# A change to a kernel

A Trainium2 kernel in raw Bass. Each change is traced through the code before it is run; then its result is given, and at the end why.

## The inputs

From the reference program:

~~~python
kernel_name = 'mk_adj_preln_d2_adj_r2_510ff8'
_drawn_inputs = setup_inputs
def setup_inputs(seed: int=0):
    np.random.seed(seed)
    _w = jnp.asarray
    def _rec_inputs():
        import jax
        import jax.numpy as jnp
        _gk = jax.random.key(seed)
        x = -0.000929 + 1 * jax.random.normal(jax.random.fold_in(_gk, 1), (4096, 128), jnp.float32)
        _a = jax.random.bernoulli(jax.random.fold_in(_gk, 2), 0.00390625, (4096, 4096))
        _a = jnp.logical_or(_a, jnp.eye(4096, dtype=bool))
        _af = _a.astype(jnp.float32)
        _af = _af * jax.random.uniform(jax.random.fold_in(_gk, 3), (4096, 4096), jnp.float32, 0.05, 1)
        adj = _af
        return (x, adj)
    x, adj = _rec_inputs()
    def _L0_gnn_setup():
        import jax, jax.numpy as jnp
        import numpy as np
        N = 4096
        H = 128
        key = jax.random.key(seed)
        k_x, k_A, k_W = jax.random.split(key, 3)
        x = jax.random.normal(k_x, (N, H), dtype=jnp.float32)
        A = jax.random.uniform(k_A, (N, N), dtype=jnp.float32)
        alpha = jnp.array([0.5], dtype=jnp.float32)
        bound = 1.0 / np.sqrt(H)
        W = jax.random.uniform(k_W, (H, H), dtype=jnp.float32, minval=-bound, maxval=bound)
        b = jnp.zeros((H,), dtype=jnp.float32)
        t = jnp.zeros((1,), dtype=jnp.float32)
        return {'t': t, 'x': x, 'A': A, 'alpha': alpha, 'W': W, 'b': b}
    _L0_gnn_all = _L0_gnn_setup()
    _L0_gnn_in = {k: v for k, v in _L0_gnn_all.items() if k in ('t', 'alpha', 'W', 'b')}
    del _L0_gnn_all
    def _L1_gnn_setup():
        import jax, jax.numpy as jnp
        import numpy as np
        def _lap_mul(A, x):
            d = 1.0 / jnp.sqrt(jnp.sum(A, axis=-1))
            return d[:, None] * (A @ (d[:, None] * x))
        key = jax.random.key(seed)
        k1, k2, k3, k4, k5, k6 = jax.random.split(key, 6)
        N, D_IN, D_OUT = (2048, 128, 128)
        x = jax.random.normal(k1, (N, D_IN), dtype=jnp.float32)
        A = jax.random.uniform(k2, (N, N), dtype=jnp.float32)
        s1 = 1.0 / np.sqrt(D_IN)
        W1 = jax.random.uniform(k3, (D_IN, D_OUT), minval=-s1, maxval=s1, dtype=jnp.float32)
        b1 = jax.random.uniform(k4, (D_OUT,), minval=-s1, maxval=s1, dtype=jnp.float32)
        W2 = jax.random.uniform(k5, (D_IN, D_OUT), minval=-s1, maxval=s1, dtype=jnp.float32)
        b2 = jax.random.uniform(k6, (D_OUT,), minval=-s1, maxval=s1, dtype=jnp.float32)
        return {'x': x, 'A': A, 'W1': W1, 'b1': b1, 'W2': W2, 'b2': b2, 'sigma': 1, 'k': 4}
    _L1_gnn_all = _L1_gnn_setup()
    _L1_gnn_in = {k: v for k, v in _L1_gnn_all.items() if k in ('W1', 'b1', 'W2', 'b2')}
    del _L1_gnn_all
    return {'x': x, 'adj': adj, 'L0_gnn_t': _L0_gnn_in['t'], 'L0_gnn_alpha': _L0_gnn_in['alpha'], 'L0_gnn_W': _L0_gnn_in['W'], 'L0_gnn_b': _L0_gnn_in['b'], 'L1_gnn_W1': _L1_gnn_in['W1'], 'L1_gnn_b1': _L1_gnn_in['b1'], 'L1_gnn_W2': _L1_gnn_in['W2'], 'L1_gnn_b2': _L1_gnn_in['b2']}
def setup_inputs(seed=0):
    import zlib
    import numpy as np
    out = dict(_drawn_inputs(seed))
    spreads = {'L0_gnn_b': (0.0, 0.1)}
    factors = {'L1_gnn_b1': 2.767}
    for name, (base, spread) in spreads.items():
        noise = np.random.default_rng([zlib.crc32(name.encode()), seed]).standard_normal(out[name].shape)
        drawn = base * np.exp(spread * noise) if base else spread * noise
        out[name] = jnp.asarray(drawn.astype(out[name].dtype))
    for name, factor in factors.items():
        out[name] = (out[name] * factor).astype(out[name].dtype)
    return out
~~~

## The kernel

This version passes the check below. Parts that the changes do not touch are left out, as marked.

~~~python
from contextlib import ExitStack
import concourse.bass as bass
from concourse import mybir
F32 = mybir.dt.float32
F32R = mybir.dt.float32r
U32 = mybir.dt.uint32
ALU = mybir.AluOpType
ACT = mybir.ActivationFunctionType
AX = mybir.AxisListType
P = 128
CHUNK = 512
K = CHUNK // P
SLOTS = 4
NEAR = 4
# ... lines 15 to 17 left out
LEAK = 0.1
DMA = 16
def graph_layers(nc, x_d, at_d, alpha_d, wt_d, b_d, w1_d, b1_d, w2_d, b2_d, ident_d, out_d, u_d):
    N, H = x_d.shape
    TILES = N // P
    CHUNKS = N // CHUNK
    GROUPS = TILES // K
    LAPS = GROUPS // SLOTS
    SWEEP = CHUNKS * GROUPS
    PAIRS = CHUNKS // 2
    assert H == P and CHUNKS % 2 == 0 and GROUPS == LAPS * SLOTS and PAIRS * 2 == 8
    x_tiles = x_d.rearrange("(t p) f -> p t f", p=P)
    out_tiles = out_d.rearrange("(t p) f -> p t f", p=P)
    u_tiles = u_d.rearrange("(t p) f -> p t f", p=P)
    with ExitStack() as ctx:
        def sb(name, shape, dt=F32):
            return ctx.enter_context(nc.sbuf_tensor(name, shape, dt))
        def sem(name):
# ... lines 36 to 45 stand in the diff
        b_row = sb("b_row", [P, P])
        b1_row = sb("b1_row", [P, P])
# ... lines 48 to 57 left out
        d_col = sb("d_col", [P, TILES])
        d2_col = sb("d2_col", [P, TILES])
# ... lines 60 to 63 left out
        pow_out = sb("pow_out", [P, 2, K])
# ... lines 65 to 68 left out
        prod_t = sb("prod_t", [P, CHUNK])
        deg_part = sb("deg_part", [P, CHUNK])
        work = sb("work", [P, K, P])
# ... lines 72 to 77 stand in the diff
        top8 = sb("top8", [P, K, TOP])
        idx8 = sb("idx8", [P, K, TOP], U32)
        dist_in = sb("dist_in", [P, K, NEAR])
        dist = sb("dist", [P, K, NEAR])
        sim_sum = sb("sim_sum", [P, K])
# ... lines 83 to 105 stand in the diff
        ps_q = psum[:, BANK_Q, :]
        x_in = sem("x_in")
        small_in = [sem(f"small_in{i}") for i in range(8)]
# ... lines 109 to 114 stand in the diff
        rstd_ready = sem("rstd_ready")
        h_norm = sem("h_norm")
# ... lines 117 to 131 stand in the diff
        zt_split = sem("zt_split")
        z_done = sem("z_done")
        q_psum = sem("q_psum")
        q_split = sem("q_split")
        q_done = sem("q_done")
        z_staged = sem("z_staged")
        pair_ready = sem("pair_ready")
        pair_free = sem("pair_free")
        row_ready = sem("row_ready")
        row_free = sem("row_free")
        dist_wanted = sem("dist_wanted")
        dist_ready = sem("dist_ready")
# ... lines 144 to 149 stand in the diff
        near_ready = sem("near_ready")
        stored = [sem(f"stored{s}") for s in range(2)]
# ... lines 152 to 157 stand in the diff
            return t[:, bass.ds(i, 1)] if not isinstance(i, int) else t[:, i:i + 1]
        def cols(t, c):
            return t[:, bass.ds(c * CHUNK, CHUNK)] if not isinstance(c, int) else t[:, c * CHUNK:(c + 1) * CHUNK]
        def over_features(v):
            return v.unsqueeze(2).to_broadcast([P, K, P])
        def over_tiles(v):
            return v.unsqueeze(1).to_broadcast([P, K, P])
        def wait_apart(eng, what, value):
            eng.wait_ge(what, value)
# ... lines 167 to 195 stand in the diff
                pe.wait_ge(h_ready, g + 1)
                if g >= 2:
                    pe.wait_ge(ht_ready, g - 1)
                for k in range(K):
                    last = nc.tensor.transpose(psum[:, BANK_T + g % 2, k * P:(k + 1) * P], feat_a[:, g * K + k, :], ident[:, :])
                last.then_inc(ht_psum, 1)
            def stream(sweep, c, par, feat, between):
                first = isinstance(c, int) and c == 0
# ... lines 204 to 219 stand in the diff
            def weights(n, rhs):
                pe.wait_ge(w_used, n + 1)
                for k in range(K):
                    last = nc.tensor.matmul(ps_w[:, k, :], prod_t[:, k * P:(k + 1) * P], rhs[:, :], start=True, stop=True)
                return last
            def finish1(c, g):
                if g == 1:
                    pe.wait_ge(y1_ready, c + 1)
                    weights(c, wt)
                    for k in range(K):
# ... lines 230 to 236 stand in the diff
                    pe.wait_ge(z_ready, c + 1)
                    pe.wait_ge(z_done, c + 1)
                    for k in range(K):
                        last = nc.tensor.transpose(ps_t[:, k * P:(k + 1) * P], norm[:, k, :], ident[:, :])
                    last.then_inc(zt_psum, 1)
                if g == 5:
# ... lines 243 to 276 stand in the diff
                        pe.wait_ge(pair_free, (i * K + k) * PAIRS + (q + 1))
                        parts = ((pick[:, :], z_norm), (z_hi_now[:, k, :], z_hi), (z_hi_now[:, k, :], z_lo),
# ... lines 279 to 291 stand in the diff
                                          (b_row, b_d), (b1_row, b1_d), (b2_row, b2_d))):
                act.dma_start(to[:, :], of).then_inc(small_in[i], DMA)
            free_at_first(act, h1_ready, sq_ready)
            for par in range(2):
                act.sem_inc(stored[par], DMA)
            def h_of(g):
                act.wait_ge(h_norm, g + 1)
                nc.scalar.activation(feat_a[:, g * K:(g + 1) * K, :], h1[:, g * K:(g + 1) * K, :], ACT.Relu).then_inc(h_ready, 1)
            def ht_of(g):
                act.wait_ge(ht_psum, g + 1)
                nc.scalar.activation(cols(h_t, g), psum[:, BANK_T + g % 2, :], ACT.Copy, scale=beta[:, 0:1]).then_inc(ht_ready, 1)
            for g in range(GROUPS):
                h_of(g)
                if g >= 1:
                    ht_of(g - 1)
            ht_of(GROUPS - 1)
            with act.Fori(0, CHUNKS) as c:
# ... lines 309 to 340 stand in the diff
            def rows_of(i, before):
                for k in range(K):
                    act.wait_ge(row_free, i * K + (k + 1))
                    for half_row in range(2):
# ... lines 345 to 351 stand in the diff
                        last = nc.scalar.activation(part, part, ACT.Copy, scale=-1.0)
                    last.then_inc(row_ready, 1)
                    if k == 1 and before:
                        similarities(i - 1, False)
            rows_of(0, False)
# ... lines 357 to 373 stand in the diff
            dve.drain()
            for t in range(TILES):
                nc.vector.bn_aggr(mean_var[:, t, :], stats[:, t, :])
            dve.drain()
            nc.vector.tensor_scalar(var_eps[:, :], mean_var[:, :, 1], LN_EPS, None, ALU.add).then_inc(var_ready, 1)
            dve.wait_ge(small_in[0], DMA)
            nc.vector.tensor_scalar(beta[:, :], alpha[:, :], -1.0, 1.0, ALU.mult, ALU.add)
            dve.wait_ge(rstd_ready, 1)
            for t in range(TILES):
                last = nc.vector.tensor_scalar(h1[:, t, :], x_sb[:, t, :], mean_var[:, t, 0:1], rstd0[:, t:t + 1],
                                               ALU.subtract, ALU.mult)
                if t % K == K - 1:
                    last.then_inc(h_norm, 1)
            def row_sums(c, g):
                dve.drain()
# ... lines 389 to 404 left out
            def finish1_a(c):
                dve.wait_ge(w_ready, c + 1)
                nc.vector.tensor_copy(tiles(deg, c), ps_deg)
                nc.vector.tensor_copy(pow_in[:, 1, :], ps_deg)
                nc.vector.tensor_scalar(out_deg[:, :], ps_deg, alpha[:, 0:1], beta[:, 0:1], ALU.mult, ALU.add)
                dve.drain()
                nc.vector.tensor_scalar(deg_zero[:, :], out_deg[:, :], 0.0, None, ALU.is_equal)
                dve.drain()
                nc.vector.tensor_tensor(deg_safe[:, :], out_deg[:, :], deg_zero[:, :], ALU.add)
                dve.drain()
                nc.vector.reciprocal(inv_deg[:, :], deg_safe[:, :])
                nc.vector.tensor_scalar(deg_zero[:, :], deg_zero[:, :], -1.0, 1.0, ALU.mult, ALU.add)
                dve.drain()
                nc.vector.tensor_tensor(inv_deg[:, :], inv_deg[:, :], deg_zero[:, :], ALU.mult)
                dve.drain()
                nc.vector.tensor_tensor(work[:, :, :], ps_w, over_features(inv_deg[:, :]), ALU.mult).then_inc(w_used, 1)
                dve.drain()
                nc.vector.tensor_tensor(work[:, :, :], work[:, :, :], over_tiles(b_row[:, :]), ALU.add)
                dve.drain()
                nc.vector.scalar_tensor_tensor(out=tiles(x_sb, c), in0=work[:, :, :], scalar=0.0, in1=tiles(x_sb, c),
                                               op0=ALU.max, op1=ALU.add)
                dve.drain()
                for k in range(K):
                    nc.vector.bn_stats(stats[:, k, :], tile_at(x_sb, c * K + k)[:, 0])
                dve.drain()
                for k in range(K):
                    nc.vector.bn_aggr(mean_var[:, k, :], stats[:, k, :])
                dve.drain()
                dve.wait_ge(h1_ready, c + 1)
                nc.vector.tensor_scalar(pow_in[:, 0, :], mean_var[:, 0:K, 1], LN_EPS, None, ALU.add).then_inc(pow_wanted, 1)
            def finish1_b(c):
                dve.wait_ge(pow_ready, c + 1)
                for k in range(K):
# ... lines 438 to 443 stand in the diff
                    mix(before, par)
                for g in range(GROUPS):
                    row_sums(c, g)
                    if before is not None and g == 1:
# ... lines 448 to 453 stand in the diff
            with dve.Fori(0, CHUNKS // 2 - 1) as i:
                sums_of(i * 2 + 1, i * 2, 0)
                sums_of(i * 2 + 2, i * 2 + 1, 1)
            sums_of(CHUNKS - 1, CHUNKS - 2, 0)
# ... lines 458 to 482 stand in the diff
                for k in range(K):
                    wait_apart(dve, row_ready, i * K + (k + 1))
                    nc.vector.max(top8[:, k, :], rows[:, k % 2, :])
                    dve.drain()
                    nc.vector.max_index(idx8[:, k, :], top8[:, k, :], rows[:, k % 2, :]).then_inc(row_free, 1)
                    if k == 2 and before:
                        degrees(i - 1)
                dve.drain()
                nc.vector.tensor_copy(tiles(near, i), idx8[:, :, 0:NEAR])
                nc.vector.tensor_scalar(dist_in[:, :, :], top8[:, :, 0:NEAR], -1.0, SIM_EPS, ALU.mult, ALU.add).then_inc(dist_wanted, 1)
            def degrees(i):
                dve.wait_ge(sim_ready, i + 1)
                nc.vector.tensor_reduce(sim_sum[:, :], tiles(sim, i), AX.X, ALU.add)
                dve.drain()
                nc.vector.tensor_tensor(sim_deg[:, :], sim_sum[:, :], tiles(deg, i), ALU.add).then_inc(deg2_wanted, 1)
            search(0, False)
            with dve.Fori(1, GROUPS) as i:
                search(i, True)
# ... lines 501 to 509 stand in the diff
                        row = gathered[:, par, k * NEAR + j, :]
                        if j == 0:
                            last = nc.vector.tensor_scalar(near_sum[:, k, :], row, s, None, ALU.mult)
                        else:
                            last = nc.vector.scalar_tensor_tensor(out=near_sum[:, k, :], in0=row, scalar=s, in1=near_sum[:, k, :],
                                                                  op0=ALU.mult, op1=ALU.add)
# ... lines 516 to 547 stand in the diff
            nc.gpsimd.memset(pick[P // 2:P // 2 + 1, :].bitcast(F32), 1.0)
            pool.drain()
# ... lines 550 to 552 left out
            with pool.Fori(0, CHUNKS) as c:
                pool.wait_ge(pow_wanted, c + 1)
                nc.gpsimd.tensor_tensor(pow_out[:, :, :], pow_in[:, :, :],
                                        neg_half[:, 0:2 * K].rearrange("p (a k) -> p a k", a=2), ALU.pow).then_inc(pow_ready, 1)
            def stage(i, k):
# ... lines 558 to 582 stand in the diff
                    wait_apart(pool, idx_ready, i * 2 + (par + 1))
                    for m in range(K * NEAR):
                        nc.gpsimd.indirect_dma_start(
                            out=gathered[:, par, m, :], out_offset=None, in_=u_d,
                            in_offset=bass.IndirectOffsetOnAxis(ap=idx_now[:, par, m:m + 1], axis=0)).then_inc(rows_in[par], DMA)
# ... lines 588 to 612 left out
~~~

## The check

Each version is built for the chip and then run in the instruction-level simulator with its race detector on. The run must end, and the outputs must be finite and agree with the reference within bounds. A version can fail by a data race, a semaphore race, a deadlock, NaN or inf, wrong values, a read of memory that it has not written, or a refusal by the build. The simulator fills memory that was never written with NaN and refuses most reads of bytes that still belong to an earlier tile.

## Change 1, to the kernel above

~~~diff
--- before.py
+++ after.py
@@ -36,10 +36,10 @@
             return ctx.enter_context(nc.semaphore(name))
         x_sb = sb("x_sb", [P, TILES, P])
         h1 = sb("h1", [P, TILES, P])
-        feat_a = sb("feat_a", [P, TILES, P])
         ring = sb("ring", [P, SLOTS, K, CHUNK])
         ident = sb("ident", [P, P])
         ones = sb("ones", [P, P])
+        zeros = sb("zeros", [P, CHUNK])
         wt = sb("wt", [P, P])
         w1 = sb("w1", [P, P])
         w2 = sb("w2", [P, P])
@@ -72,6 +72,7 @@
         norm = sb("norm", [P, K, P])
         square = sb("square", [P, K, P])
         z_sq_t = sb("z_sq_t", [P, CHUNK])
+        feat_now = sb("feat_now", [P, K, P])
         z_hi_now = sb("z_hi_now", [P, K, P], F32R)
         z_lo_now = sb("z_lo_now", [P, K, P], F32R)
         pick = sb("pick", [P, P], F32R)
@@ -83,23 +84,29 @@
         sim_deg = sb("sim_deg", [P, K])
         idx_now = sb("idx_now", [P, 2, K * NEAR], U32)
         KB = 1024
-        arena = sb("arena", [P, 80 * KB // 4])
-        arena_at = nc.sbuf_base - 80 * KB
+        arena = sb("arena", [P, 112 * KB // 4])
+        arena_at = nc.sbuf_base - 112 * KB
         def region(name, offset, shape, dt=F32):
-            return nc.alloc_sbuf_tensor_at(name, shape, dt, offset=arena_at + offset)
-        feat_b = region("feat_b", 0, [P, TILES, P])
-        h_t = region("h_t", 16 * KB, [P, N])
+            return nc.alloc_sbuf_tensor_at(name, shape, dt, offset=arena_at + offset * KB)
+        h_t = region("h_t", 32, [P, N])
+        acc = region("acc", 48, [P, K, CHUNK])
+        feat_a = region("feat_a", 64, [P, TILES, P])
+        feat_b = [region(f"feat_b_{x}", o, [P, TILES, P], F32R) for x, o in (("hi", 0), ("lo", 16))]
+        a_parts2 = [region(f"a2_{x}", o, [P, 2, K, CHUNK], F32R) for x, o in (("hi", 80), ("lo", 96))]
+        z_hi = region("z_hi", 32, [P, N], F32R)
+        z_lo = region("z_lo", 48, [P, N], F32R)
+        z_norm = region("z_norm", 64, [P, N], F32R)
         rows = region("rows", 0, [P, 2, N])
-        z_hi = region("z_hi", 32 * KB, [P, N], F32R)
-        z_lo = region("z_lo", 48 * KB, [P, N], F32R)
-        acc = region("acc", 64 * KB, [P, K, CHUNK])
-        z_norm = region("z_norm", 64 * KB, [P, N], F32R)
-        gathered = region("gathered", 32 * KB, [P, 2, K * NEAR, P])
-        near_sum = region("near_sum", 48 * KB, [P, K, P])
-        x1_b2 = region("x1_b2", 50 * KB, [P, K, P])
-        out_sb = region("out_sb", 52 * KB, [P, 2, K, P])
+        feat_c = [region(f"feat_c_{x}", o, [P, TILES, P], F32R) for x, o in (("hi", 80), ("lo", 96))]
+        a_parts3 = [region(f"a3_{x}", o, [P, 2, K, CHUNK], F32R) for x, o in (("hi", 0), ("lo", 16))]
+        gathered = region("gathered", 32, [P, 2, K * NEAR, P])
+        y_all = region("y_all", 48, [P, N])
+        near_sum = region("near_sum", 64, [P, K, P])
+        x1_b2 = region("x1_b2", 66, [P, K, P])
+        out_sb = region("out_sb", 68, [P, 2, K, P])
         psum = ctx.enter_context(nc.psum_tensor("psum", [P, 8, CHUNK], F32))
         BANK_W, BANK_DEG, BANK_T, BANK_Q = 2, 3, 4, 5
+        BANK_PAIRS = 4
         ps_w = psum[:, BANK_W, :].rearrange("p (k f) -> p k f", k=K)
         ps_deg = psum[:, BANK_DEG, 0:K]
         ps_t = psum[:, BANK_T, :]
@@ -109,6 +116,9 @@
         load_done = [sem(f"load_done{s}") for s in range(SLOTS)]
         pe_groups = sem("pe_groups")
         dve_groups = sem("dve_groups")
+        hi_ready = sem("hi_ready")
+        tile_in = [sem(f"tile_in{k}") for k in range(K)]
+        tile_used = sem("tile_used")
         unread = sem("unread")
         consts = sem("consts")
         var_ready = sem("var_ready")
@@ -117,15 +127,18 @@
         h_ready = sem("h_ready")
         ht_psum = sem("ht_psum")
         ht_ready = sem("ht_ready")
-        prod_ready = sem("prod_ready")
         y1_ready = sem("y1_ready")
         y_ready = sem("y_ready")
+        y_kept = sem("y_kept")
+        near_psum = sem("near_psum")
+        y3_ready = sem("y3_ready")
         w_ready = sem("w_ready")
         w_used = sem("w_used")
         pow_wanted = sem("pow_wanted")
         pow_ready = sem("pow_ready")
         norm_ready = sem("norm_ready")
         h1_ready = sem("h1_ready")
+        feat_b_ready = sem("feat_b_ready")
         z_ready = sem("z_ready")
         sq_ready = sem("sq_ready")
         zt_psum = sem("zt_psum")
@@ -144,6 +157,7 @@
         sim_ready = sem("sim_ready")
         deg2_wanted = sem("deg2_wanted")
         feat_ready = sem("feat_ready")
+        feat_c_ready = sem("feat_c_ready")
         u_stored = sem("u_stored")
         idx_ready = sem("idx_ready")
         rows_in = [sem(f"rows_in{s}") for s in range(2)]
@@ -152,6 +166,8 @@
         def free_at_first(eng, *whats):
             for what in whats:
                 eng.sem_inc(what, 1)
+        EARLY = 2
+        at_tiles = at_d.rearrange("c g p (k n) -> g k p c n", k=K)
         def tiles(t, c):
             return t[:, bass.ds(c * K, K)] if not isinstance(c, int) else t[:, c * K:(c + 1) * K]
         def tile_at(t, i):
@@ -167,29 +183,50 @@
             eng.sem_inc(unread, 1)
         def tiles_of(d, c):
             return tiles(d, c)
+        def early_tile(k):
+            return ring[:, SLOTS // 2 + k // 2, (k % 2) * EARLY:(k % 2 + 1) * EARLY, :]
+        def arrived(eng, sweep, c, g):
+            before = sweep * CHUNKS * LAPS - (EARLY * LAPS if sweep == 2 else 0)
+            eng.wait_ge(load_done[g % SLOTS], (c * LAPS + (g // SLOTS + 1 + before)) * DMA)
+        def split_count(sweep, c, g):
+            return c * GROUPS + (g + 1 + ((sweep - 1) * SWEEP - (EARLY * GROUPS if sweep == 2 else 0)))
         block = ctx.enter_context(nc.Block())
         @block.sync
         def _(sp):
             for g in range(GROUPS):
                 sp.dma_start(x_sb[:, g * K:(g + 1) * K, :], x_tiles[:, g * K:(g + 1) * K, :]).then_inc(x_in, DMA)
             def load(sweep, c, g):
-                n = c * GROUPS + g + sweep * SWEEP
-                if sweep or not isinstance(c, int) or n >= SLOTS:
+                n = c * GROUPS + g + (sweep * SWEEP - (EARLY * GROUPS if sweep == 2 else 0))
+                if sweep == 0 and (not isinstance(n, int) or n >= SLOTS):
                     sp.wait_ge(pe_groups, n - SLOTS + 1)
-                    if sweep == 0:
-                        sp.wait_ge(dve_groups, n - SLOTS + 1)
-                    elif sweep == 1 and isinstance(c, int):
-                        sp.wait_ge(dve_groups, min(SWEEP, n - SLOTS + 1))
+                if sweep == 1 and isinstance(n, int) and n - SLOTS < SWEEP:
+                    sp.wait_ge(pe_groups, n - SLOTS + 1)
+                if not isinstance(n, int) or n >= SLOTS:
+                    sp.wait_ge(dve_groups, n - SLOTS + 1)
                 sp.dma_start(ring[:, g % SLOTS].rearrange("p k n -> p (k n)"),
                              at_d[c, g]).then_inc(load_done[g % SLOTS], DMA)
-            for sweep in range(3):
+            for sweep in range(2):
                 for g in range(GROUPS):
                     load(sweep, 0, g)
                 with sp.Fori(1, CHUNKS) as c:
                     for g in range(GROUPS):
                         load(sweep, c, g)
-        def arrived(eng, sweep, c, g):
-            eng.wait_ge(load_done[g % SLOTS], (c * LAPS + g // SLOTS + 1 + sweep * CHUNKS * LAPS) * DMA)
+            def load_tiles(i, first):
+                for k in range(K):
+                    if not first:
+                        sp.wait_ge(tile_used, i * K + k + 1 - K)
+                    sp.dma_start(early_tile(k), at_tiles[i, k][:, 0:EARLY, :]).then_inc(tile_in[k], DMA)
+            sp.wait_ge(dve_groups, 2 * SWEEP)
+            load_tiles(0, True)
+            with sp.Fori(1, GROUPS) as i:
+                load_tiles(i, False)
+            for g in range(GROUPS):
+                if g % SLOTS == SLOTS // 2 and g < SLOTS:
+                    sp.wait_ge(tile_used, TILES)
+                load(2, EARLY, g)
+            with sp.Fori(EARLY + 1, CHUNKS) as c:
+                for g in range(GROUPS):
+                    load(2, c, g)
         @block.tensor
         def _(pe):
             def transposes(g):
@@ -204,16 +241,31 @@
                 for g in range(GROUPS):
                     if sweep == 0 and first:
                         transposes(g)
-                    if sweep == 1 and first:
-                        pe.wait_ge(h1_ready, g + 2)
-                    if sweep == 2 and first:
-                        pe.wait_ge(feat_ready, g + 1)
                     arrived(pe, sweep, c, g)
                     for k in range(K):
                         t = g * K + k
                         last = nc.tensor.matmul(psum[:, par, :], feat[:, t, :], ring[:, g % SLOTS, k, :],
-                                                start=(t == 0), stop=(t == TILES - 1 and sweep < 2),
-                                                skip_group_check=(sweep == 2))
+                                                start=(t == 0), stop=(t == TILES - 1))
+                    last.then_inc(pe_groups, 1)
+                    if between is not None:
+                        between(g)
+            def stream_parts(sweep, c, par, feat, a_parts, between):
+                for g in range(GROUPS):
+                    if sweep == 1 and isinstance(c, int) and c == 0:
+                        pe.wait_ge(feat_b_ready, g + 2)
+                    if sweep == 2 and g == 0:
+                        pe.wait_ge(y_kept, c - 1)
+                    if sweep == 2 and isinstance(c, int) and c == EARLY:
+                        pe.wait_ge(feat_c_ready, g + 1)
+                    pe.wait_ge(hi_ready, split_count(sweep, c, g))
+                    for k in range(K):
+                        for m in range(2):
+                            nc.tensor.matmul(psum[:, par, :], feat[m][:, g * K + k, :], a_parts[0][:, g % 2, k, :],
+                                             start=(g == k == m == 0), stop=False)
+                    pe.wait_ge(dve_groups, split_count(sweep, c, g) + SWEEP)
+                    for k in range(K):
+                        last = nc.tensor.matmul(psum[:, par, :], feat[0][:, g * K + k, :], a_parts[1][:, g % 2, k, :],
+                                                start=False, stop=(g == GROUPS - 1 and k == K - 1))
                     last.then_inc(pe_groups, 1)
                     if between is not None:
                         between(g)
@@ -230,7 +282,7 @@
                         last = nc.tensor.matmul(ps_deg[:, k:k + 1], deg_part[:, k * P:(k + 1) * P], ones[:, 0:1], start=True, stop=True)
                     last.then_inc(w_ready, 1)
             def finish2(c, g):
-                if g == 1:
+                if g == 0:
                     pe.wait_ge(y_ready, c + 1)
                     weights(c + CHUNKS, w1).then_inc(w_ready, 1)
                 if g == 3:
@@ -243,34 +295,44 @@
                     pe.wait_ge(zt_split, c + 1)
                     pe.wait_ge(q_done, c + 1)
                     nc.tensor.matmul(ps_q, ones[:, :], z_sq_t[:, :], start=True, stop=True).then_inc(q_psum, 1)
-            def finish3(c, par, g):
-                if g == 4:
+            def finish3(c, g):
+                if g == 5:
                     pe.wait_ge(near_ready, c + 1)
-                    for k in range(K):
-                        last = nc.tensor.matmul(psum[:, par, k * P:(k + 1) * P], near_sum[:, k, :], ident[:, :],
-                                                start=False, stop=(k == K - 1), skip_group_check=True)
-                    last.then_inc(prod_ready, 1)
-                if g == 6:
-                    pe.wait_ge(y_ready, c + CHUNKS + 1)
+                    pe.wait_ge(y3_ready, c + 1)
+                    for k in range(K):
+                        last = nc.tensor.transpose(ps_t[:, k * P:(k + 1) * P], near_sum[:, k, :], ident[:, :])
+                    last.then_inc(near_psum, 1)
+                if g == 7:
+                    pe.wait_ge(y3_ready, c + 2)
                     weights(c + 2 * CHUNKS, w2).then_inc(w_ready, 1)
-            def run_sweep(sweep, feat, before, finish):
-                stream(sweep, 0, 0, feat, before)
-                with pe.Fori(0, CHUNKS // 2 - 1) as i:
-                    stream(sweep, i * 2 + 1, 1, feat, lambda g: finish(i * 2, 0, g))
-                    stream(sweep, i * 2 + 2, 0, feat, lambda g: finish(i * 2 + 1, 1, g))
-                stream(sweep, CHUNKS - 1, 1, feat, lambda g: finish(CHUNKS - 2, 0, g))
-            free_at_first(pe, zt_psum, q_psum, prod_ready)
+            free_at_first(pe, zt_psum, q_psum, near_psum)
+            def run_sweep(first, stream, before, finish):
+                stream(first, 0, before)
+                with pe.Fori(0, (CHUNKS - first) // 2 - 1) as i:
+                    for j in range(1, 3):
+                        stream(i * 2 + (first + j), j % 2, lambda g, c=i * 2 + (first + j), j=j: finish(c, g))
+                stream(CHUNKS - 1, 1, lambda g: finish(CHUNKS - 1, g))
             for i in range(1, 8):
                 pe.wait_ge(small_in[i], DMA)
             pe.wait_ge(consts, 1)
-            run_sweep(0, feat_a, None, lambda c, par, g: finish1(c, g))
-            run_sweep(1, feat_b, lambda g: finish1(CHUNKS - 1, g), lambda c, par, g: finish2(c, g))
+            run_sweep(0, lambda c, par, b: stream(0, c, par, feat_a, b), None, lambda c, g: finish1(c - 1, g))
+            run_sweep(0, lambda c, par, b: stream_parts(1, c, par, feat_b, a_parts2, b),
+                      lambda g: finish1(CHUNKS - 1, g), lambda c, g: finish2(c - 1, g))
             for g in range(GROUPS):
                 finish2(CHUNKS - 1, g)
             pe.wait_ge(z_done, CHUNKS + 1)
             pe.wait_ge(q_done, CHUNKS + 1)
             pe.wait_ge(w_used, 2 * CHUNKS + 1)
-            with pe.Fori(0, GROUPS) as i:
+            for b in range(EARLY):
+                nc.tensor.matmul(psum[:, b, :], zeros[:, 0:P], zeros[:, :], start=True, stop=False, skip_group_check=True)
+            def early(i, k):
+                pe.wait_ge(feat_ready, i + 1)
+                pe.wait_ge(tile_in[k], (i + 1) * DMA)
+                for b in range(EARLY):
+                    last = nc.tensor.matmul(psum[:, b, :], feat_now[:, k, :], early_tile(k)[:, b, :],
+                                            start=False, stop=False, skip_group_check=True)
+                last.then_inc(tile_used, 1)
+            def distances(i, lag):
                 for k in range(K):
                     pe.wait_ge(z_staged, i * K + (k + 1))
                     for q in range(PAIRS):
@@ -279,13 +341,25 @@
                                  (z_lo_now[:, k, :], z_hi))
                         for m, (lhs, rhs) in enumerate(parts):
                             for b in range(2):
-                                last = nc.tensor.matmul(psum[:, 2 * q + b, :], lhs, cols(rhs, 2 * q + b),
+                                last = nc.tensor.matmul(psum[:, BANK_PAIRS + 2 * (q % 2) + b, :], lhs, cols(rhs, 2 * q + b),
                                                         start=(m == 0), stop=(m == len(parts) - 1))
                         last.then_inc(pair_ready, 1)
-            pe.wait_ge(pair_free, (TILES + 1) * PAIRS)
-            run_sweep(2, feat_a, None, finish3)
-            for g in range(GROUPS):
-                finish3(CHUNKS - 1, 1, g)
+                    if lag:
+                        early(i - 2, k)
+            for i in range(2):
+                distances(i, False)
+            with pe.Fori(2, GROUPS) as i:
+                distances(i, True)
+            for i in range(GROUPS - 2, GROUPS):
+                for k in range(K):
+                    early(i, k)
+            pe.wait_ge(pair_free, TILES * PAIRS + 2)
+            pe.wait_ge(y_kept, EARLY)
+            run_sweep(EARLY, lambda c, par, b: stream_parts(2, c, par, feat_c, a_parts3, b),
+                      lambda g: finish3(0, g), lambda c, g: finish3(c - 2, g))
+            for c in range(CHUNKS - 2, CHUNKS):
+                for g in range(GROUPS):
+                    finish3(c, g)
         @block.scalar
         def _(act):
             for i, (to, of) in enumerate(((alpha, alpha_d), (ident, ident_d), (wt, wt_d), (w1, w1_d), (w2, w2_d),
@@ -309,32 +383,50 @@
                 act.wait_ge(norm_ready, c + 1)
                 nc.scalar.activation(tiles(h1, c), norm[:, :, :], ACT.Relu)
                 nc.scalar.activation(tiles(d_col, c), pow_out[:, 1, :], ACT.Copy)
-                for k in range(K):
-                    last = nc.scalar.activation(tile_at(feat_b, c * K + k)[:, 0], norm[:, k, :], ACT.Relu, scale=pow_out[:, 1, k:k + 1])
-                last.then_inc(h1_ready, 1)
-            def product(sweep, c, par, done, value):
-                act.wait_ge(done, value)
-                act.wait_ge(w_ready, c + sweep * CHUNKS)
-                nc.scalar.activation(prod_t[:, :], psum[:, par, :], ACT.Copy).then_inc(y_ready, 1)
-            with act.Fori(0, CHUNKS // 2) as i:
-                for par in range(2):
-                    c = i * 2 + par
-                    product(1, c, par, pe_groups, c * GROUPS + SWEEP + GROUPS)
+                act.wait_ge(feat_b_ready, c + 1)
+                for k in range(K):
+                    nc.scalar.activation(feat_now[:, k, :], norm[:, k, :], ACT.Relu, scale=pow_out[:, 1, k:k + 1])
+                act.drain()
+                nc.scalar.activation(tiles(feat_b[0], c), feat_now[:, :, :], ACT.Copy).then_inc(h1_ready, 1)
+            def upper(sweep, c, g, a_parts):
+                act.wait_ge(pe_groups, split_count(sweep, c, g) + (SWEEP - 2))
+                arrived(act, sweep, c, g)
+                nc.scalar.activation(a_parts[0][:, g % 2], ring[:, g % SLOTS], ACT.Copy).then_inc(hi_ready, 1)
+            def finish2(c, par, g):
+                if g == 1:
+                    act.wait_ge(pe_groups, c * GROUPS + (SWEEP + GROUPS))
+                    act.wait_ge(w_ready, c + CHUNKS)
+                    nc.scalar.activation(prod_t[:, :], psum[:, par, :], ACT.Copy).then_inc(y_ready, 1)
+                if g == 4:
                     act.drain()
                     wait_apart(act, z_ready, c + 1)
                     for k in range(K):
                         last = nc.scalar.activation(square[:, k, :], norm[:, k, :], ACT.Square,
                                                     accum_out=tile_at(sq_col, c * K + k))
                     last.then_inc(sq_ready, 1)
+                if g == 5:
                     act.wait_ge(zt_psum, c + 2)
                     act.wait_ge(q_psum, c + 1)
                     nc.scalar.activation(cols(z_hi, c), ps_t, ACT.Copy)
                     nc.scalar.activation(z_sq_t[:, :], ps_t, ACT.Square).then_inc(zt_split, 1)
+                if g == 7:
                     act.wait_ge(q_psum, c + 2)
                     nc.scalar.activation(cols(z_norm, c), ps_q, ACT.Copy, scale=-0.5).then_inc(q_split, 1)
+            def chunk2(c, before, par):
+                for g in range(GROUPS):
+                    upper(1, c, g, a_parts2)
+                    if before is not None:
+                        finish2(before, par, g)
+            chunk2(0, None, None)
+            with act.Fori(0, CHUNKS // 2 - 1) as i:
+                chunk2(i * 2 + 1, i * 2, 0)
+                chunk2(i * 2 + 2, i * 2 + 1, 1)
+            chunk2(CHUNKS - 1, CHUNKS - 2, 0)
+            for g in range(GROUPS):
+                finish2(CHUNKS - 1, 1, g)
             act.wait_ge(q_done, CHUNKS + 1)
             act.drain()
-            act.sem_inc(pair_free, PAIRS)
+            act.sem_inc(pair_free, 2)
             def similarities(i, last):
                 act.wait_ge(dist_ready, i + 1)
                 nc.scalar.activation(tiles(sim, i), dist[:, :, :], ACT.Exp, scale=-0.5).then_inc(sim_ready, 1)
@@ -345,7 +437,7 @@
                         for q in range(half_row * PAIRS // 2, (half_row + 1) * PAIRS // 2):
                             wait_apart(act, pair_ready, (i * K + k) * PAIRS + (q + 1))
                             nc.scalar.activation(rows[:, k % 2, q * 2 * CHUNK:(q + 1) * 2 * CHUNK],
-                                                 psum[:, 2 * q:2 * q + 2, :].rearrange("p b n -> p (b n)"),
+                                                 psum[:, BANK_PAIRS + 2 * (q % 2):BANK_PAIRS + 2 * (q % 2) + 2, :].rearrange("p b n -> p (b n)"),
                                                  ACT.Relu, scale=-2.0, bias=tile_at(sq_col, i * K + k)).then_inc(pair_free, 1)
                         act.drain()
                         part = rows[:, k % 2, half_row * N // 2:(half_row + 1) * N // 2]
@@ -357,17 +449,37 @@
             with act.Fori(1, GROUPS) as i:
                 rows_of(i, True)
             similarities(GROUPS - 1, True)
-            with act.Fori(0, CHUNKS // 2) as i:
-                for par in range(2):
-                    c = i * 2 + par
-                    product(2, c, par, prod_ready, c + 2)
-                    act.wait_ge(w_used, c + 2 * CHUNKS + 2)
-                    act.dma_start(tiles_of(out_tiles, c), out_sb[:, par]).then_inc(stored[par], DMA)
-            for par in range(2):
-                act.wait_ge(stored[par], (CHUNKS // 2 + 1) * DMA)
+            def keep(c, par):
+                nc.scalar.activation(cols(y_all, c), psum[:, par, :], ACT.Copy).then_inc(y_kept, 1)
+            def chunk3(c, before, store, slot):
+                for g in range(GROUPS):
+                    upper(2, c, g, a_parts3)
+                    if g == 1 and before is not None:
+                        act.wait_ge(pe_groups, split_count(2, c, g) + (SWEEP - 2))
+                        keep(c - 1, before)
+                    if g == 3 and store is not None:
+                        store_out(store, slot)
+            def store_out(c, slot):
+                act.wait_ge(w_used, c + (2 * CHUNKS + 2))
+                act.dma_start(tiles_of(out_tiles, c), out_sb[:, slot]).then_inc(stored[slot], DMA)
+            act.wait_ge(tile_used, TILES)
+            act.wait_ge(row_free, TILES + 2)
+            for b in range(EARLY):
+                keep(b, b)
+            chunk3(EARLY, None, None, None)
+            chunk3(EARLY + 1, 0, 0, 0)
+            with act.Fori(EARLY // 2 + 1, CHUNKS // 2) as i:
+                chunk3(i * 2, 1, i * 2 - 3, 1)
+                chunk3(i * 2 + 1, 0, i * 2 - 2, 0)
+            act.wait_ge(pe_groups, split_count(2, CHUNKS - 1, GROUPS - 1) + SWEEP)
+            keep(CHUNKS - 1, 1)
+            for c in range(CHUNKS - 3, CHUNKS):
+                store_out(c, c % 2)
+            for slot in range(2):
+                act.wait_ge(stored[slot], (CHUNKS // 2 + 1) * DMA)
         @block.vector
         def _(dve):
-            free_at_first(dve, w_used, z_done, q_done)
+            free_at_first(dve, w_used, z_done, q_done, y3_ready, feat_b_ready)
             dve.wait_ge(x_in, GROUPS * DMA)
             for t in range(TILES):
                 nc.vector.bn_stats(stats[:, t, :], x_sb[:, t, :])
@@ -438,6 +550,10 @@
                     last = nc.vector.tensor_scalar(norm[:, k, :], tile_at(x_sb, c * K + k)[:, 0], mean_var[:, k, 0:1],
                                                    pow_out[:, 0, k:k + 1], ALU.subtract, ALU.mult)
                 last.then_inc(norm_ready, 1)
+            def finish1_c(c):
+                dve.wait_ge(h1_ready, c + 2)
+                nc.vector.tensor_tensor(tiles(feat_b[1], c), feat_now[:, :, :], tiles(feat_b[0], c).bitcast(F32),
+                                        ALU.subtract).then_inc(feat_b_ready, 1)
             dve.wait_ge(small_in[5], DMA)
             def sums_of(c, before, par=None):
                 if before is not None:
@@ -448,6 +564,8 @@
                         finish1_a(before)
                     if before is not None and g == 2:
                         finish1_b(before)
+                    if before is not None and g == 4:
+                        finish1_c(before)
                 fold_sums()
             sums_of(0, None)
             dve.wait_ge(ht_ready, GROUPS)
@@ -458,25 +576,44 @@
             mix(CHUNKS - 1, 1)
             finish1_a(CHUNKS - 1)
             finish1_b(CHUNKS - 1)
+            finish1_c(CHUNKS - 1)
+            def lower(sweep, c, g, a_parts):
+                dve.wait_ge(hi_ready, split_count(sweep, c, g))
+                nc.vector.tensor_tensor(a_parts[1][:, g % 2], ring[:, g % SLOTS], a_parts[0][:, g % 2].bitcast(F32),
+                                        ALU.subtract).then_inc(dve_groups, 1)
+            def finish2(c, g):
+                if g == 2:
+                    dve.drain()
+                    dve.wait_ge(w_ready, c + (CHUNKS + 1))
+                    for k in range(K):
+                        last = nc.vector.scalar_tensor_tensor(out=work[:, k, :], in0=ps_w[:, k, :], scalar=tile_at(d_col, c * K + k),
+                                                              in1=b1_row[:, :], op0=ALU.mult, op1=ALU.add)
+                    last.then_inc(w_used, 1)
+                    dve.drain()
+                    dve.wait_ge(h1_ready, CHUNKS + 1)
+                    dve.wait_ge(zt_psum, c + 1)
+                    dve.wait_ge(sq_ready, c + 1)
+                    nc.vector.scalar_tensor_tensor(out=norm[:, :, :], in0=work[:, :, :], scalar=LEAK, in1=work[:, :, :],
+                                                   op0=ALU.mult, op1=ALU.max).then_inc(z_ready, 1)
+                if g == 6:
+                    dve.wait_ge(zt_split, c + 1)
+                    nc.vector.tensor_tensor(cols(z_lo, c), ps_t, cols(z_hi, c).bitcast(F32), ALU.subtract).then_inc(z_done, 1)
+                if g == 7:
+                    dve.wait_ge(q_split, c + 1)
+                    low = cols(z_norm, c)[P // 2:P]
+                    nc.vector.scalar_tensor_tensor(out=low, in0=ps_q[P // 2:P], scalar=-0.5, in1=low.bitcast(F32),
+                                                   op0=ALU.mult, op1=ALU.subtract).then_inc(q_done, 1)
+            def chunk2(c, before):
+                for g in range(GROUPS):
+                    lower(1, c, g, a_parts2)
+                    if before is not None:
+                        finish2(before, g)
             dve.wait_ge(small_in[6], DMA)
-            with dve.Fori(0, CHUNKS) as c:
-                dve.wait_ge(w_ready, c + CHUNKS + 1)
-                for k in range(K):
-                    last = nc.vector.scalar_tensor_tensor(out=work[:, k, :], in0=ps_w[:, k, :], scalar=tile_at(d_col, c * K + k),
-                                                          in1=b1_row[:, :], op0=ALU.mult, op1=ALU.add)
-                last.then_inc(w_used, 1)
-                dve.drain()
-                dve.wait_ge(h1_ready, CHUNKS + 1)
-                dve.wait_ge(zt_psum, c + 1)
-                dve.wait_ge(sq_ready, c + 1)
-                nc.vector.scalar_tensor_tensor(out=norm[:, :, :], in0=work[:, :, :], scalar=LEAK, in1=work[:, :, :],
-                                               op0=ALU.mult, op1=ALU.max).then_inc(z_ready, 1)
-                dve.wait_ge(zt_split, c + 1)
-                nc.vector.tensor_tensor(cols(z_lo, c), ps_t, cols(z_hi, c).bitcast(F32), ALU.subtract).then_inc(z_done, 1)
-                dve.wait_ge(q_split, c + 1)
-                lower = cols(z_norm, c)[P // 2:P]
-                nc.vector.scalar_tensor_tensor(out=lower, in0=ps_q[P // 2:P], scalar=-0.5, in1=lower.bitcast(F32),
-                                               op0=ALU.mult, op1=ALU.subtract).then_inc(q_done, 1)
+            chunk2(0, None)
+            with dve.Fori(1, CHUNKS) as c:
+                chunk2(c, c - 1)
+            for g in range(GROUPS):
+                finish2(CHUNKS - 1, g)
             dve.sem_inc(row_free, 2)
             def search(i, before):
                 dve.drain()
@@ -501,9 +638,9 @@
             degrees(GROUPS - 1)
             def lay_indices(c, par):
                 nc.vector.tensor_copy(idx_now[:, par, :].rearrange("p (k j) -> p k j", k=K), tiles(near, c)).then_inc(idx_ready, 1)
-            def near_sums(i, c, par):
-                dve.wait_ge(rows_in[par], (i + 1) * (K * NEAR * DMA))
-                dve.wait_ge(prod_ready, c + 1)
+            def near_sums(c, par, uses):
+                dve.wait_ge(rows_in[par], uses * (K * NEAR * DMA))
+                dve.wait_ge(near_psum, c + 1)
                 for j in range(NEAR):
                     for k in range(K):
                         s = tile_at(sim, c * K + k)[:, 0, j:j + 1]
@@ -516,32 +653,51 @@
                     if j < NEAR - 1:
                         dve.drain()
                 last.then_inc(near_ready, 1)
+            def product(c):
+                dve.wait_ge(y_kept, c + 1)
+                dve.wait_ge(w_ready, c + 2 * CHUNKS)
+                dve.wait_ge(near_psum, c + 2)
+                nc.vector.tensor_tensor(prod_t[:, :], ps_t, cols(y_all, c), ALU.add).then_inc(y3_ready, 1)
+            def outputs(c, par, uses):
+                dve.drain()
                 nc.vector.tensor_tensor(x1_b2[:, :, :], tiles(x_sb, c), over_tiles(b2_row[:, :]), ALU.add)
-            def outputs(i, c, par):
-                dve.drain()
-                dve.wait_ge(w_ready, c + 2 * CHUNKS + 1)
-                dve.wait_ge(stored[par], (i + 1) * DMA)
+                dve.drain()
+                dve.wait_ge(w_ready, c + (2 * CHUNKS + 1))
+                dve.wait_ge(stored[par], uses * DMA)
                 for k in range(K):
                     last = nc.vector.scalar_tensor_tensor(out=out_sb[:, par, k, :], in0=ps_w[:, k, :], scalar=tile_at(d2_col, c * K + k),
                                                           in1=x1_b2[:, k, :], op0=ALU.mult, op1=ALU.add)
                 last.then_inc(w_used, 1)
+            def chunk3(c, par, uses, out, out_uses):
+                for g in range(GROUPS):
+                    lower(2, c, g, a_parts3)
+                    if g == 1 and out is not None:
+                        outputs(out, 1 - par, out_uses)
+                    if g == 4:
+                        near_sums(c - EARLY, par, uses)
+                        lay_indices(c, par)
+                    if g == 6:
+                        product(c - EARLY)
             dve.wait_ge(small_in[7], DMA)
             dve.drain()
             for par in range(2):
                 lay_indices(par, par)
-            with dve.Fori(0, CHUNKS // 2 - 1) as i:
-                for par in range(2):
-                    near_sums(i, i * 2 + par, par)
-                    lay_indices(i * 2 + (par + 2), par)
-                    outputs(i, i * 2 + par, par)
-            for par in range(2):
-                near_sums(CHUNKS // 2 - 1, CHUNKS - 2 + par, par)
-                outputs(CHUNKS // 2 - 1, CHUNKS - 2 + par, par)
+            chunk3(EARLY, 0, 1, None, None)
+            chunk3(EARLY + 1, 1, 1, 0, 1)
+            with dve.Fori(EARLY // 2 + 1, CHUNKS // 2) as i:
+                chunk3(i * 2, 0, i, i * 2 - 3, i - 1)
+                chunk3(i * 2 + 1, 1, i, i * 2 - 2, i)
+            outputs(CHUNKS - 3, 1, CHUNKS // 2 - 1)
+            for c in range(CHUNKS - 2, CHUNKS):
+                near_sums(c, c % 2, CHUNKS // 2)
+                product(c)
+                outputs(c, c % 2, CHUNKS // 2)
         @block.gpsimd
         def _(pool):
             nc.gpsimd.memset(neg_half[:, :], -0.5)
             nc.gpsimd.memset(half[:, :, :], 0.5)
             nc.gpsimd.memset(pick[:, :].bitcast(F32), 0.0)
+            nc.gpsimd.memset(zeros[:, :], 0.0)
             pool.drain()
             nc.gpsimd.memset(pick[0:1, :].bitcast(F32), 1.0)
             pool.drain()
@@ -558,25 +714,41 @@
                 at = (bass.ds((i * K + k) * P, P) if not isinstance(i, int) else slice((i * K + k) * P, (i * K + k + 1) * P))
                 nc.gpsimd.tensor_copy(z_hi_now[:, k, :], z_hi[:, at].bitcast(F32))
                 nc.gpsimd.tensor_copy(z_lo_now[:, k, :], z_lo[:, at].bitcast(F32)).then_inc(z_staged, 1)
-            def scaled(i):
+            def roots(i):
                 pool.wait_ge(dist_wanted, i + 1)
                 nc.gpsimd.tensor_tensor(dist[:, :, :], dist_in[:, :, :], half[:, :, :], ALU.pow).then_inc(dist_ready, 1)
+            def scaled(i, first):
                 pool.wait_ge(deg2_wanted, i + 1)
                 nc.gpsimd.tensor_tensor(tiles(d2_col, i), sim_deg[:, :], neg_half[:, 0:K], ALU.pow)
                 pool.drain()
-                nc.gpsimd.tensor_tensor(tiles(feat_a, i), tiles(h1, i), tiles(d2_col, i).unsqueeze(2).to_broadcast([P, K, P]),
+                if not first:
+                    pool.wait_ge(tile_used, i * K)
+                    pool.wait_ge(u_stored, i * DMA)
+                nc.gpsimd.tensor_tensor(feat_now[:, :, :], tiles(h1, i), over_features(tiles(d2_col, i)),
                                         ALU.mult).then_inc(feat_ready, 1)
-                pool.wait_ge(feat_ready, i + 1)
-                pool.dma_start(tiles_of(u_tiles, i), tiles(feat_a, i)).then_inc(u_stored, DMA)
+                pool.drain()
+                pool.dma_start(tiles_of(u_tiles, i), feat_now[:, :, :]).then_inc(u_stored, DMA)
+                nc.gpsimd.tensor_copy(tiles(feat_c[0], i), feat_now[:, :, :])
+                pool.drain()
+                nc.gpsimd.tensor_tensor(tiles(feat_c[1], i), feat_now[:, :, :], tiles(feat_c[0], i).bitcast(F32),
+                                        ALU.subtract).then_inc(feat_c_ready, 1)
+            def step(i, before):
+                for k in range(K):
+                    pool.wait_ge(pair_ready, (i * K + k + 1) * PAIRS)
+                    stage(i + 1, k)
+                if before:
+                    scaled(i - 1, before == "first")
+                roots(i)
             pool.wait_ge(z_done, CHUNKS + 1)
             for k in range(K):
                 stage(0, k)
-            with pool.Fori(0, GROUPS - 1) as i:
-                for k in range(K):
-                    pool.wait_ge(pair_ready, (i * K + k + 1) * PAIRS)
-                    stage(i + 1, k)
-                scaled(i)
-            scaled(GROUPS - 1)
+            step(0, None)
+            step(1, "first")
+            with pool.Fori(2, GROUPS - 1) as i:
+                step(i, "later")
+            scaled(GROUPS - 2, False)
+            roots(GROUPS - 1)
+            scaled(GROUPS - 1, False)
             pool.wait_ge(u_stored, GROUPS * DMA)
             with pool.Fori(0, CHUNKS // 2) as i:
                 for par in range(2):
~~~

### Trace

1. Hunks in order. With N=4096: TILES=32, CHUNKS=8, K=4, GROUPS=8, LAPS=2, SWEEP=64, PAIRS=4, EARLY=2.
- Allocations: `feat_a` moves into the arena; `zeros` and `feat_now` are new; the arena grows from 80 to 112 KB and its regions are laid out anew; `BANK_PAIRS = 4`.
- Semaphores: `hi_ready`, `tile_in`, `tile_used`, `y_kept`, `near_psum`, `y3_ready`, `feat_b_ready` and `feat_c_ready` are added; `prod_ready` goes.
- SP: the waits in `load` change; `load_tiles` feeds half the ring; sweep 2 starts at chunk 2.
- PE: `stream_parts` (F32R hi/lo), `finish2` at g==0, a new `finish3`, `early` in banks 0 and 1, distances in banks 4 to 7.
- ACT: `upper`, `finish2` by group, `keep`, `store_out`, `pair_free` seeded with 2.
- DVE: `finish1_c`, `lower`, `finish2`, `product`, `outputs` by group.
- Pool: `zeros` memset, `roots`, `scaled` through `feat_now`, `step`.

2. Space. The arena adds 32 KB, `zeros` 2 and `feat_now` 2, and `feat_a` gives back 16: +20 KB. The large printed names come to about 200 KiB (arena 112, `x_sb`+`h1`+`ring` 64, small matrices and 2 KiB buffers about 24). The Trainium skill gives about 208 KiB usable after the DMA scratch. Lines 48 to 57, 60 to 63 and 65 to 68 are left out, so the total cannot be formed exactly. No overflow is shown.

3. Do arena regions collide while alive? `feat_b` (0–32) is used through sweep 1, then `rows` lies there; `rows` is first written after `pair_ready`, which PE posts after its sweep 1 matmuls. `a_parts3` replaces `rows` only after `act.wait_ge(row_free, TILES + 2)`: 2 seeded plus 32, so 34 means every search is over. `gathered` over `z_hi` follows `u_stored` at 8·16, which needs `deg2_wanted` 8 and so all distances. These are ordered.

4. Ring and loads. Sweep 1, c=0, g=0: n=64, waits `pe_groups` 61 and `dve_groups` 61; g=3 waits 64 and 64; g=4 waits `dve_groups` 65, which comes from `lower`. Sweep 2, c=2, g=0: n=128, waits 125; `arrived` computes (4+1+28)=33 laps, and the slot had 32 before. The counts agree.

5. Split slots. `split_count(1,c,g)` is c·8+g+1 =: s. `upper` waits `pe_groups` ≥ s+62, so slot g%2 is rewritten after PE finished split s−2, and PE had waited for `lower` of s−2. `lower` waits `hi_ready` ≥ s. No overwrite is possible here.

6. `feat_now` in sweep 0. `feat_b_ready` starts at 1 through `free_at_first`; ACT at c waits c+1; `finish1_c(c)` waits `h1_ready` c+2 (seeded 1) and raises `feat_b_ready` to c+2. For c=0: 1, then 2, then ACT at c=1 waits 2. PE in sweep 1, chunk 0 waits g+2, matching tile group g. Balanced, provided each `finish1_c` is reached.

7. Is each reached, and does PE get past the sweep boundary? The last sweep 0 chunk is followed up inside sweep 1: `run_sweep(0, lambda c, par, b: stream_parts(1, ...), lambda g: finish1(CHUNKS - 1, g), ...)`. Inside `run_sweep(0, ..., None, ...)` for the first sweep, the Fori runs i=0..2 and calls `finish1(c - 1, g)` for c=1..6, then c=7 gives `finish1(6, g)`. So `finish1(7, ·)` exists only as the `between` of sweep 1 chunk 0, and its body sits under `if g == 1:`.

8. PE by hand from there. g=0: `pe.wait_ge(feat_b_ready, 2)` is met; `pe.wait_ge(hi_ready, 1)` is met, since ACT's `upper(1,0,0)` needs `pe_groups` 63 and the load; eight hi matmuls run. Next comes `pe.wait_ge(dve_groups, split_count(sweep, c, g) + SWEEP)`, which is 1+64 = 65. Only after it come the lo matmuls, `between(0)` (nothing for finish1), then g=1 in full, and then `between(1)`, which runs `weights(7, wt)` and `last.then_inc(w_ready, 1)`.

9. Who raises `dve_groups` to 65? Sweep 0 gives 64, one per group. The increment is in left-out lines, but the old `min(SWEEP, n - SLOTS + 1)` and the new `sp.wait_ge(dve_groups, 2 * SWEEP)` fit a total of 64 for sweep 0. The printed increment beyond that is in `lower`, whose first call is `chunk2(0, None)`.

10. DVE by hand. After `sums_of(CHUNKS - 1, CHUNKS - 2, 0)` its stream reads `mix(CHUNKS - 1, 1)`, `finish1_a(CHUNKS - 1)`, `finish1_b(CHUNKS - 1)`, `finish1_c(CHUNKS - 1)`, then `chunk2(0, None)`. `finish1_a(7)` begins with `dve.wait_ge(w_ready, c + 1)`, that is 8. Could `w_ready` already be 8? `finish1(0)` to `finish1(6)` give 7; the other increments are in `finish2` and `finish3`, later on PE. The eighth is `finish1(7)`, the one of step 8.

11. So PE at sweep 1, g=0 waits for `dve_groups` 65, which needs DVE's `lower(1,0,0)`, which stands behind `finish1_a(7)`, which waits for `w_ready` 8, which PE issues only after g=1. Each engine's instruction stream is its own and in order past a wait, and a wait on `w_ready` is not passed by `lower`. The old code had no such cycle: its sweep 1 matmuls read the ring directly, without waiting for DVE work on the new chunk; only SP's `min(SWEEP, ...)` looked at `dve_groups`. Can ACT, SP or Pool break it? None of them increments `w_ready` or `dve_groups`. The cycle holds on every schedule.

12. Remaining places, briefly. Pair slots: pair p waits `pair_free` p+1, and with 2 seeded this means relu p−2 is done, which is right for two slots. Pool: for j=1 to 6 `scaled(j)` waits `tile_used` 4j, raised by `early(j-1, ·)` inside `distances(j+1)`, whose staged operands were made in `step(j)` before `scaled(j-1)`; no cycle there. Gathers: near_sums uses 1,1,2,2,3,3,4,4 match eight `idx_ready` increments. `early_tile` is [P,2,512] and matches `at_tiles[i, k][:, 0:2, :]`. Banks 0 and 1 stay in an open accumulation when `keep` reads them; the Trainium skill says hardware allows a synchronised read of a partial sum, and the builder's view of an unstopped group is not shown. These come later than the stall.

13. Weighing. The stall at the start of sweep 1 is certain and is met before any distance, gather or output code. No data race in sweep 0 was found that would be reported before it. The forecast is a deadlock between PE and DVE: `dve_groups` 65 against `w_ready` 8, with ACT, SP and Pool then standing still behind them.

Verdict before the run: it deadlocks (chance of passing: 3 in 100).

### Result

The version deadlocked.

~~~text
DeadlockException: Deadlock detected!
simulate(): machine quiescent with 33 timeline(s) still parked — deadlock:
  core 0 I-188: parked on SemWait { wait: SyncWait { sync_type: semaphore, id: 114, ant_name: Some("dve_groups"), wait_mode: sem_ge_imm, wait_value: Some(65), wait_reg: None }, receive_overhead_ns: 0 }
  core 0 I-3780: parked on SemWait { wait: SyncWait { sync_type: semaphore, id: 134, ant_name: Some("w_ready"), wait_mode: sem_ge_imm, wait_value: Some(8), wait_reg: None }, receive_overhead_ns: 7 }
  core 0 I-4683: parked on SemWait { wait: SyncWait { sync_type: semaphore, id: 136, ant_name: Some("pow_wanted"), wait_mode: sem_ge_reg, wait_value: None, wait_reg: Some("Pool_tmp_4680") }, receive_overhead_ns: 35 }
  core 0 I-5049: parked on SemWait { wait: SyncWait { sync_type: semaphore, id: 138, ant_name: Some("norm_ready"), wait_mode: sem_ge_reg, wait_value: None, wait_reg: Some("Activation_tmp_2525") }, receive_overhead_ns: 4 }
  core 0 I-686: parked on SemWait { wait: SyncWait { sync_type: semaphore, id: 115, ant_name: Some("hi_ready"), wait_mode: sem_ge_imm, wait_value: Some(1), wait_reg: None }, receive_overhead_ns: 29 }
[cut]
~~~

## Trying a fix

Step 11 found the misplaced `finish1(CHUNKS - 1, g)` behind `w_ready` 8. The message closes it earlier, through ACT: PE parks on `hi_ready` 1, ACT on `norm_ready`, DVE on `w_ready` 8. `dve_groups` 65 fits SP's load of group 4. PE must post `w_ready` before sweep 1.

~~~diff
--- before.py
+++ after.py
@@ -317,6 +317,8 @@
             pe.wait_ge(consts, 1)
             run_sweep(0, lambda c, par, b: stream(0, c, par, feat_a, b), None, lambda c, g: finish1(c - 1, g))
+            for g in range(GROUPS):
+                finish1(CHUNKS - 1, g)
             run_sweep(0, lambda c, par, b: stream_parts(1, c, par, feat_b, a_parts2, b),
-                      lambda g: finish1(CHUNKS - 1, g), lambda c, g: finish2(c - 1, g))
+                      None, lambda c, g: finish2(c - 1, g))
             for g in range(GROUPS):
                 finish2(CHUNKS - 1, g)
~~~

PE now needs only `y1_ready` 8 and `w_used` 8, which sweep 0 supplies, and posts `w_ready` 8. DVE can finish chunk 7, ACT receives `norm_ready` 8 and reaches `upper`, and DVE reaches `lower`. Increment totals and space do not change. The later printed counts balance on a recount, but none of that code has run: the open groups read by `keep` and Pool's drain before its DMA are the main risks. Chance of passing: 76 in 100.

The patched version passed the check.

The run confirms that PE, ACT and DVE pass the boundary and that the later code ends with right values; it was not run on a chip. The patch cures the fault. It gives up interleaving chunk 7's `weights` with sweep 1, but adds no needless wait: ACT's order already holds `hi_ready` 1 behind `norm_ready` 8. To regain that overlap, ACT's trip 7 and DVE's finishing calls would have to move among the first `upper` and `lower` calls.

## Why change 1 failed

The deciding rule shows in the message, whose timelines stand parked: each engine's stream stops at an unmet wait. Here every member of the ring had its work placed behind such a wait. Before the change sweep 1's matmuls read the ring directly and used no operand made by ACT or DVE from the new chunk, so PE could pass groups 0 and 1 and post the eighth count. The chip would hang too; the Trainium skill lists unsatisfiable semaphore waits as a cause of hangs.

The trace in hindsight. The forecast was right. Steps 7 and 10 decided it: PE's `finish1(7)` comes after group 1, while DVE needs `w_ready` 8 first.

Step 8 is false in "`pe.wait_ge(hi_ready, 1)` is met": ACT is still in trip 7 of its loop, so `hi_ready` is 0, and "eight hi matmuls run" is false with it. Step 11 is false in "PE at sweep 1, g=0 waits for `dve_groups` 65": PE parks one wait earlier. Step 13 is false in "between PE and DVE" with ACT "standing still behind them": ACT is a member of the ring. The cycle traced would still have stopped PE had ACT been free (not run).

Step 9 rested partly on left-out lines. So did the fix's statement that `y1_ready` 8 is supplied: the increment of `y1_ready` is not printed, and the passing run bears the statement out. The space doubt of step 2 is settled for this build: the simulator ran. The doubt of step 12 about reading banks 0 and 1 in an unstopped group is settled for the check: the patched version passed with those reads unchanged.

To carry over. When a sweep's last follow-up work is interleaved into the next sweep and that sweep gains operands prepared by other engines, write each engine's stream in order at the boundary, and check that no producer of the first group stands behind a wait that the consumer satisfies only after that group.
